# A change to a kernel

A Trainium2 kernel in raw Bass. Each change is traced through the code before it is run; then its result is given, and at the end why.

## The inputs

The reference program's inputs, by name, type and shape:

~~~text
L0_attn_a_x: float32 [4, 512, 512]
L0_attn_a_Wq: float32 [512, 512]
L0_attn_a_Wk: float32 [512, 128]
L0_attn_a_Wv: float32 [512, 128]
L0_attn_a_Wo: float32 [512, 512]
L0_attn_b_Wq: float32 [512, 512]
L0_attn_b_bq: float32 [512]
L0_attn_b_Wk: float32 [512, 512]
L0_attn_b_bk: float32 [512]
L0_attn_b_Wv: float32 [512, 512]
L0_attn_b_bv: float32 [512]
L0_attn_b_Wo: float32 [512, 512]
L0_attn_b_bo: float32 [512]
L0_ffn_gate_q: int32 [1376, 512]
L0_ffn_gate_scale: float32 [1376]
L0_ffn_gate_A: float32 [512, 32]
L0_ffn_gate_B: float32 [32, 1376]
L0_ffn_up_q: int32 [1376, 512]
L0_ffn_up_scale: float32 [1376]
L0_ffn_up_A: float32 [512, 32]
L0_ffn_up_B: float32 [32, 1376]
L0_ffn_down_q: int32 [512, 1376]
L0_ffn_down_scale: float32 [512]
L0_ffn_down_A: float32 [1376, 32]
L0_ffn_down_B: float32 [32, 512]
~~~

## The kernel

This version passes the check below. Parts that the changes do not touch are left out, as marked.

~~~python
from contextlib import ExitStack
import numpy as np
import concourse.bass as bass
from concourse import mybir
F32 = mybir.dt.float32
F32R = mybir.dt.float32r
BF16 = mybir.dt.bfloat16
F16 = mybir.dt.float16
I32 = mybir.dt.int32
ALU = mybir.AluOpType
ACT = mybir.ActivationFunctionType
AX_X = mybir.AxisListType.X
P = 128
BATCH, T, D = 4, 512, 512
NT = T // P
KD = D // P
HEADS, HD = 32, 16
KV_GQA = 8
ROPE_BASE = 500000.0
INTER, RANK = 1376, 32
# ... lines 21 to 24 left out
PARTS = 6
STK = PARTS * HD
MAXROW = STK
ROWS = STK + 4
# ... lines 29 to 31 left out
PAIRS = HEADS // 2
PCOLS = 2 * (512 + 384 + 256 + 128)
class Signal:
    def __init__(self, sem, per_batch, credit=0):
        self.sem, self.per_batch, self.credit = sem, per_batch, credit
    def at(self, b, k):
        return b * self.per_batch + (k + self.credit)
class Phase:
# ... lines 40 to 46 left out
    def __exit__(self, *failed):
        if failed[0] is None:
            with self.nc.Block() as block:
                @block.sync
                def _(sp):
# ... lines 52 to 54 left out
class Ring:
    SLOTS = 3
    def __init__(self, ctx, phase, nc, name, uses):
        self.psum = ctx.enter_context(nc.psum_tensor(f"{name}_ring", [P, self.SLOTS, 1024], F32))
        self.place = {u: (i % self.SLOTS, i // self.SLOTS) for i, u in enumerate(uses)}
# ... lines 60 to 64 left out
    def give_credits(self, eng):
        for s in range(self.SLOTS):
            eng.sem_inc(self.freed[s].sem, 1)
    def take(self, pe, b, use):
        s, n = self.place[use]
        pe.wait_ge(self.freed[s].sem, self.freed[s].at(b, n))
        return self.psum[:, s, :]
# ... lines 72 to 78 left out
    def is_filled(self, use):
        return self.filled[self.place[use][0]].sem
    def is_free(self, use):
        return self.freed[self.place[use][0]].sem
def constants(ctx, nc):
    identf = ctx.enter_context(nc.sbuf_tensor("identf", [P, P], F32))
    identb = ctx.enter_context(nc.sbuf_tensor("identb", [P, P], BF16))
    mask_qk = ctx.enter_context(nc.sbuf_tensor("mask_qk", [P, P], BF16))
    mask_kq = ctx.enter_context(nc.sbuf_tensor("mask_kq", [P, P], BF16))
    made = ctx.enter_context(nc.semaphore("constants_cleared"))
    with nc.Block() as block:
        @block.gpsimd
        def _(pool):
            pool.memset(identf[:], 0.0)
            pool.memset(identb[:], 0.0)
# ... lines 94 to 96 left out
            for m in (identf, identb):
# ... lines 98 to 103 left out
    return identf, identb, mask_qk, mask_kq
class Norm:
    def __init__(self, ctx, phase, nc, name, ring, identf, x_dram, xn=None):
        sb = lambda n, s, d: ctx.enter_context(nc.sbuf_tensor(f"{name}_{n}", s, d))
        sem = lambda n: phase.semaphore(f"{name}_{n}")
        self.ring, self.identf, self.x_dram, self.nc = ring, identf, x_dram, nc
        self.x = sb("x", [P, NT, D], F32)
        self.xn = sb("xn", [P, 2, D], F32) if xn is None else xn
# ... lines 112 to 126 left out
    def credits(self, sp):
        for t in range(NT):
            sp.sem_inc(self.stored[t].sem, 16)
# ... lines 130 to 137 left out
    def statistics(self, dve, b, t):
# ... lines 139 to 141 left out
        dve.sem_inc(self.stats_seen, 1)
# ... lines 143 to 150 left out
    def normalise(self, dve, b, t):
        dve.wait_ge(self.rstd_made.sem, self.rstd_made.at(b, t + 1))
        if t >= 2:
            self.ring.read(dve, b, f"X{t - 2}")
        dve.tensor_scalar(self.xn[:, t % 2, :], self.x[:, t, :], self.mv[:, t, 0:1],
                          self.rstd[:, t:t + 1], ALU.subtract, ALU.mult).then_inc(self.normed.sem, 1)
    def transpose(self, pe, b, t):
        out = self.ring.take(pe, b, f"X{t}")
        pe.wait_ge(self.normed.sem, self.normed.at(b, t + 1))
        for f in range(KD):
            mm = pe.transpose(out[:, f * P:(f + 1) * P], self.xn[:, t % 2, f * P:(f + 1) * P],
                              self.identf[:])
        mm.then_inc(self.ring.is_filled(f"X{t}"), 1)
    def split_hi(self, act, b, t, use="X", done=None):
        dst, done = self.xt, done or self.hi_made
        src = self.ring.read(act, b, f"{use}{t}")[:, 0:D].rearrange("p (f t) -> p f t", f=KD)
        act.copy(dst[:, 0, :, t * P:(t + 1) * P], src).then_inc(done.sem, 1)
    def split_lo(self, dve, b, t, use="X", hi=None):
        hi = hi or self.hi_made
        src = self.ring.read(dve, b, f"{use}{t}")[:, 0:D].rearrange("p (f t) -> p f t", f=KD)
        dve.wait_ge(hi.sem, hi.at(b, t + 1))
        tok = slice(t * P, (t + 1) * P)
        dve.tensor_tensor(self.xt[:, 1, :, tok], src, self.xt[:, 0, :, tok].bitcast(F32), ALU.subtract)\
           .then_inc(self.ring.is_free(f"{use}{t}"), 1)
def passes(pe, out, pairs, start=True, stop=True):
    for i, (w, x) in enumerate(pairs):
        mm = pe.matmul(out, w, x, start=start and i == 0, stop=stop and i == len(pairs) - 1)
    return mm
class Timetable:
    SUB = 5
    def __init__(self, units, plan, head, n_parts):
        self.units, self.n_parts = units, n_parts
        self.cut = self.SUB * (PAIRS // units)
# ... lines 184 to 190 stand in the diff
        body = line(0, self.cut, end) + line(1, 0, self.cut)
        tasks = {}
        for pos, (b, s, i) in enumerate(body):
            tasks[pos] = [(k, b + bb, u, t) for k, bb, u, t in plan.get(s * self.SUB + i, [])]
        self.body = (body, tasks)
        n = end - self.cut
        last = {p: [x for x in tasks[p] if x[1] == 0] for p in range(n)}
        for q, x in enumerate(("C0", "C1", "C2", "C3", "O0", "O1", "O2", "O3")):
            last[n + 1 + q] = [(x[0], 0, 0, int(x[1]))]
        self.tail = (body[:n] + [None] * 10, last)
# ... lines 201 to 209 stand in the diff
class Banks:
    def __init__(self, phase, name, psum, n, table):
        self.psum, self.n, self.filled, self.freed, self.places, self.base = psum, n, [], [], {}, {}
        self.filled = [phase.semaphore(f"{name}_task_bank{i}_filled") for i in range(n)]
        self.freed = [phase.semaphore(f"{name}_task_bank{i}_freed") for i in range(n)]
        before = [0] * n
        for key, region, times in (("head", table.head, 1), ("body", table.body, BATCH - 1),
                                   ("tail", table.tail, 1)):
            names = table.names(region)
            per = [len(range(i, len(names), n)) for i in range(n)]
            self.base[key] = (list(before), per)
            self.places[key] = {u: (i % n, i // n) for i, u in enumerate(names)}
            before = [x + times * p for x, p in zip(before, per)]
# ... lines 223 to 227 left out
    def take(self, pe, where, use):
        bank, n = self._at(where, use)
        pe.wait_ge(self.freed[bank], n + 1)
        return self.psum[:, bank, :]
# ... lines 232 to 238 left out
    def all_emptied(self, eng, where, uses, take=None):
        skip = None if take is None else self.places[where[0]][take][0]
# ... lines 241 to 244 left out
    def is_filled(self, where, use):
        return self.filled[self._at(where, use)[0]]
    def is_free(self, where, use):
        return self.freed[self._at(where, use)[0]]
def attention(nc, phase, name, consts, x_dram, y_dram, w_dram, kv_heads, units, plan, head,
              rope_dram=None, bias_dram=None, biassel_dram=None):
    identf, identb, mask_qk, mask_kq = consts
    rope, biased = rope_dram is not None, bias_dram is not None
    rep = HEADS // kv_heads
    HU, KU = HEADS // units, kv_heads // units
    NQ, NKV = HU * HD, KU * HD
    NU = NQ + 2 * NKV
    OO = units * NU
    WN = OO + D
    NST = HU + KU
    TPARTS = -(-NST // 8)
# ... lines 261 to 266 stand in the diff
    with ExitStack() as ctx:
        sb = lambda n, s, d: ctx.enter_context(nc.sbuf_tensor(f"{name}_{n}", s, d))
        sem = lambda n: phase.semaphore(f"{name}_{n}")
        scores = ctx.enter_context(nc.psum_tensor(f"{name}_scores", [P, 3, EW], F32))
        maxima = ctx.enter_context(nc.psum_tensor(f"{name}_maxima", [P, 2, EW], F32))
        av = ctx.enter_context(nc.psum_tensor(f"{name}_av", [P, EW], F32))
        banks = Banks(phase, name, ctx.enter_context(nc.psum_tensor(f"{name}_tasks", [P, 2, 512], F32)),
                      2, table)
        x = sb("x", [P, NT, D], F32)
# ... lines 276 to 280 left out
        stacks = sb("stacks", [ROWS, 2, NST, T], BF16)
        v = sb("v", [P, 2, NT, KU, VW], BF16)
        staged = sb("staged", [P, NT, NST, PARTS, HD], BF16)
        rest = sb("rest", [P, 2, NU], F32)
        stats = sb("stats", [P, NT, 6], F32)
        mv = sb("mv", [P, NT, 2], F32)
        var = sb("var", [P, NT], F32)
        rstd = sb("rstd", [P, NT], F32)
        power = sb("power", [P, 1], F32)
# ... lines 290 to 301 stand in the diff
            turned = sb("turned", [P, 2, NQ + NKV], F32)
        if biased:
            biasraw, biashi = region[:, 2 * WN:2 * WN + D], region[:, 2 * WN + D:2 * WN + 2 * D]
            selraw = region[:, 2 * WN + 2 * D:2 * WN + 2 * D + (units + 1) * P + 1]
            bias = sb("bias", [P, D], F32R)
            sel = sb("sel", [P, units + 1, P], F32R)
        w_loaded = [sem(f"w{i}_loaded") for i in range(2)]
        w_hi_made, w_lo_made = sem("w_hi_made"), sem("w_lo_made")
        extra_loaded, extra_hi, extra_made = sem("extra_loaded"), sem("extra_hi"), sem("extra_made")
        ones_set, shift_set, bias_cleared = sem("ones_set"), sem("shift_set"), sem("bias_cleared")
        UT = units * NT
# ... lines 313 to 327 left out
        qk_rest = Signal(sem("qk_rest"), UT)
        mid_made = Signal(sem("mid_made"), UT)
        low_made = Signal(sem("low_made"), UT, 2)
        replicated = Signal(sem("replicated"), UT)
        nmax_chain = Signal(sem("nmax_chain"), 3 * PAIRS)
        nmax_split = Signal(sem("nmax_split"), PAIRS)
        SB = [2, 2, 1]
        scores_filled = [Signal(sem(f"scores{i}_filled"), SB[i] * PAIRS) for i in range(3)]
        scores_freed = [Signal(sem(f"scores{i}_freed"), SB[i] * PAIRS, 1) for i in range(3)]
# ... lines 337 to 348 stand in the diff
            return s // STEPS
# ... lines 350 to 372 stand in the diff
            with eng.Fori(0, BATCH - 1) as b:
                part(table.body, ("body", b), b)
            part(table.tail, ("tail", 0), BATCH - 1)
        @block.sync
        def _(sp):
            for i in range(2):
                sp.sem_inc(stored[i].sem, 16)
            for t in range(NT):
                sp.dma_start(x[:, t, :], x_dram[0, t]).then_inc(x_loaded[t].sem, 16)
# ... lines 382 to 395 left out
            def residual(where, b):
# ... lines 397 to 401 left out
                for t in range(NT):
                    banks.emptied(sp, where, ("O", 0, t, 0))
# ... lines 404 to 406 left out
            with sp.Fori(0, BATCH - 1) as b:
                next_tokens(b)
                residual(("body", b), b)
# ... lines 410 to 413 left out
        def _(pool):
            ones_rows = slice(MAXROW, ROWS)
            pool.memset(stacks[ones_rows, :, HU:NST, :], 1.0).then_inc(ones_set, 1)
            pool.wait_ge(ones_set, 1)
            pool.memset(v[:, :, :, :, 3 * HD:3 * HD + 1], 1.0).then_inc(ones_set, 1)
            pool.wait_ge(ones_set, 2)
            def part(region, where, b0):
                for pos, step in enumerate(region[0]):
                    for _, bb, _, t in table.started(region, pos + 2, 0, "X"):
                        pool.wait_ge(var_made.sem, var_made.at(b0 + bb, t + 1))
                        pool.tensor_tensor(rstd[:, t:t + 1], var[:, t:t + 1], power[:], ALU.pow)\
                            .then_inc(rstd_made.sem, 1)
                    for _, bb, u, t in table.started(region, pos, 4 if rope else 3, "P"):
                        k = u * NT + t
                        r = rest[:, k % 2, :]
                        pool.wait_ge(mid_made.sem, mid_made.at(b0 + bb, k + 1))
                        pool.tensor_tensor(staged[:, t, 0:HU, Q_LO, :], split_cols(r[:, 0:NQ]),
                                           staged[:, t, 0:HU, SLOT_MID, :], ALU.subtract)
                        pool.tensor_tensor(staged[:, t, HU:NST, K_LO, :], split_cols(r[:, NQ:NQ + NKV]),
                                           staged[:, t, HU:NST, SLOT_MID, :], ALU.subtract)
                        pool.tensor_tensor(v[:, u % 2, t, :, 2 * HD:3 * HD], split_cols(r[:, NQ + NKV:NU]),
                                           v[:, u % 2, t, :, HD:2 * HD], ALU.subtract)\
                            .then_inc(low_made.sem, 1)
                    if step is not None:
                        bs, s, i = step
                        b = b0 + bs
                        n = SUB * s + i
# ... lines 441 to 447 stand in the diff
        def _(act):
            for sems in (banks.freed, [f.sem for f in scores_freed + maxima_freed]):
# ... lines 450 to 457 stand in the diff
                act.copy(w[:, HI, f, :], wraw[:, f % 2, :]).then_inc(w_hi_made, 1)
            if biased:
                act.wait_ge(extra_loaded, 32)
                act.copy(biashi.bitcast(F32R), biasraw)
                act.copy(sel[:].rearrange("p a n -> p (a n)"), selraw[:, 0:(units + 1) * P])\
                   .then_inc(extra_hi, 1)
                act.wait_ge(extra_made, 1)
            act.wait_ge(w_lo_made, KD)
            def part(region, where, b0):
                for pos, step in enumerate(region[0]):
                    for kind, bb, _, t in table.started(region, pos, 1, "X", "C"):
                        src = banks.read(act, where, (kind, 0, t, 0)).rearrange("p (f t) -> p f t", f=KD)
                        dst, made = (xt, xhi_made) if kind == "X" else (ct, chi_made)
                        act.copy(dst[:, HI, :, t * P:(t + 1) * P], src).then_inc(made.sem, 1)
                    for _, bb, u, t in table.started(region, pos, 1, "P"):
                        psum = banks.read(act, where, ("P", u, t, 0))
                        if not rope:
                            act.copy(staged[:, t, :, SLOT_HI, :], split_cols(psum[:, 0:NQ + NKV]))\
                               .then_inc(qk_hi.sem, 1)
                        act.copy(v[:, u % 2, t, :, 0:HD], split_cols(psum[:, NQ + NKV:NU]))\
                           .then_inc(v_hi.sem, 1)
                    if rope:
                        for _, bb, u, t in table.started(region, pos, 2, "P"):
                            k = u * NT + t
                            act.wait_ge(roped.sem, roped.at(b0 + bb, k + 1))
                            act.copy(staged[:, t, :, SLOT_HI, :], split_cols(rest[:, k % 2, 0:NQ + NKV]))\
                               .then_inc(qk_hi.sem, 1)
                    for _, bb, u, t in table.started(region, pos, 3 if rope else 2, "P"):
                        k = u * NT + t
                        act.wait_ge(qk_rest.sem, qk_rest.at(b0 + bb, k + 1))
                        act.copy(staged[:, t, :, SLOT_MID, :], split_cols(rest[:, k % 2, 0:NQ + NKV]))
# ... lines 489 to 496 stand in the diff
                        b = b0 + bs
# ... lines 498 to 506 stand in the diff
                           .then_inc(scores_freed[sbk].sem, 1)
            whole(act, part)
        @block.vector
        def _(dve):
            dve.memset(power[:], -0.5)
            if biased:
                dve.memset(biasraw, 0.0).then_inc(bias_cleared, 1)
            dve.memset(stacks[MAXROW:ROWS, :, 0:HU, :], SHIFT).then_inc(shift_set, 1)
            for f in range(KD):
# ... lines 516 to 524 left out
            def statistics(b, t):
# ... lines 526 to 528 left out
                dve.sem_inc(stats_seen, 1)
# ... lines 530 to 537 left out
            def rotate(where, b, u, t):
                k, n = u * NT + t, NST
                q = banks.read(dve, where, ("P", u, t, 0))[:, 0:NQ + NKV]
                q = q.rearrange("p (h a d) -> p h a d", a=2, d=HD // 2)
                shape = [P, n, HD // 2]
                ta = turned[:, 0, :].rearrange("p (h a d) -> p h a d", a=2, d=HD // 2)
                tb = turned[:, 1, :].rearrange("p (h a d) -> p h a d", a=2, d=HD // 2)
                dve.wait_ge(low_made.sem, low_made.at(b, k - 1))
                for a in range(2):
                    half = slice(a * HD // 2, (a + 1) * HD // 2)
# ... lines 548 to 553 left out
                dve.tensor_tensor(rest[:, k % 2, 0:NQ + NKV], turned[:, 0, :], turned[:, 1, :],
                                  ALU.add).then_inc(roped.sem, 1)
            def remainder(where, b, u, t):
                k = u * NT + t
                dst = rest[:, k % 2, 0:NQ + NKV]
                if rope:
                    src = dst
                else:
                    src = banks.read(dve, where, ("P", u, t, 0))[:, 0:NQ + NKV]
                    dve.wait_ge(low_made.sem, low_made.at(b, k - 1))
                dve.wait_ge(qk_hi.sem, qk_hi.at(b, k + 1))
                dve.tensor_tensor(split_cols(dst), split_cols(src), staged[:, t, :, SLOT_HI, :],
                                  ALU.subtract).then_inc(qk_rest.sem, 1)
            def value_remainder(where, b, u, t):
                k = u * NT + t
                src = banks.read(dve, where, ("P", u, t, 0))[:, NQ + NKV:NU]
                dve.tensor_tensor(split_cols(rest[:, k % 2, NQ + NKV:NU]), split_cols(src),
                                  v[:, u % 2, t, :, 0:HD], ALU.subtract)\
                   .then_inc(banks.is_free(where, ("P", u, t, 0)), 1)
            def replicate(b, u, t):
                k = u * NT + t
                dve.wait_ge(mid_made.sem, mid_made.at(b, k + 1))
                st = staged[:, t]
                hi, mid = st[:, :, SLOT_HI:SLOT_HI + 1, :], st[:, :, SLOT_MID, :]
                dve.tensor_copy(st[:, 0:HU, 0:2, :], hi[:, 0:HU].broadcast_to([P, HU, 2, HD]))
                dve.tensor_copy(st[:, 0:HU, 4, :], mid[:, 0:HU])
                dve.tensor_copy(st[:, HU:NST, 4:6, :], hi[:, HU:NST].broadcast_to([P, KU, 2, HD]))
                dve.tensor_copy(st[:, HU:NST, 0, :], mid[:, HU:NST]).then_inc(replicated.sem, 1)
            def reduce_max(b, s, k):
                mb, nth = k % 2, MB[k % 2] * s + k // 2
                dve.wait_ge(maxima_filled[mb].sem, maxima_filled[mb].at(b, nth + 1))
                nm, h, src = nmax[:, s % 2], k % 2, maxima[:, mb, :]
                if k < 2:
                    dve.tensor_reduce(nm[:, 0, h:h + 1], src[:, 0:P], AX_X, ALU.max, negate=True)
                    last = dve.tensor_reduce(nm[:, 1, h:h + 1], src[:, P:3 * P], AX_X, ALU.max, negate=True)
                else:
                    qt = 1 + k // 2
                    last = dve.tensor_reduce(nm[:, qt, h:h + 1], src[:, 0:(qt + 1) * P], AX_X, ALU.max,
# ... lines 592 to 599 left out
                dve.wait_ge(nmax_chain.sem, nmax_chain.at(b, 3 * s + 2))
                dve.tensor_copy(np_[:, :, :, 1], nr).then_inc(nmax_chain.sem, 1)
                dve.wait_ge(nmax_chain.sem, nmax_chain.at(b, 3 * s + 3))
                dve.tensor_tensor(np_[:, :, :, 2], nr, np_[:, :, :, 1], ALU.subtract)\
                   .then_inc(nmax_split.sem, 1)
            def max_rows(b, s):
                dve.wait_ge(rows_filled.sem, rows_filled.at(b, s + 1))
                src = av[MAXROW:MAXROW + 3, :].bitcast(BF16)
                h, _, _ = heads(s, 0)
                dve.tensor_copy(stacks[MAXROW:MAXROW + 3, unit(s) % 2, h:h + 2, :],
# ... lines 610 to 622 stand in the diff
            def part(region, where, b0):
                for pos, step in enumerate(region[0]):
                    for _, bb, _, t in table.started(region, pos + 3, 0, "X"):
                        statistics(b0 + bb, t)
                    for _, bb, _, t in table.started(region, pos + 1, 0, "X"):
                        normalise(b0 + bb, t)
                    for kind, bb, _, t in table.started(region, pos, 1, "X", "C"):
                        src = banks.read(dve, where, (kind, 0, t, 0)).rearrange("p (f t) -> p f t", f=KD)
                        dst, made = (xt, xhi_made) if kind == "X" else (ct, chi_made)
                        dve.wait_ge(made.sem, made.at(b0 + bb, t + 1))
                        tok = slice(t * P, (t + 1) * P)
                        dve.tensor_tensor(dst[:, LO, :, tok], src, dst[:, HI, :, tok].bitcast(F32),
                                          ALU.subtract).then_inc(banks.is_free(where, (kind, 0, t, 0)), 1)
                    for _, bb, _, t in table.started(region, pos, 1, "O"):
                        y = banks.read(dve, where, ("O", 0, t, 0))
                        dve.wait_ge(res_loaded[t % 2].sem, res_loaded[t % 2].at(b0 + bb, 16 * (t // 2 + 1)))
                        dve.tensor_tensor(res[:, t % 2, :], y, res[:, t % 2, :], ALU.add)\
                           .then_inc(banks.is_free(where, ("O", 0, t, 0)), 1)
                    for _, bb, u, t in table.started(region, pos, 1, "P"):
                        dve.wait_ge(v_hi.sem, v_hi.at(b0 + bb, u * NT + t + 1))
                        if rope:
                            rotate(where, b0 + bb, u, t)
                        else:
                            remainder(where, b0 + bb, u, t)
                        value_remainder(where, b0 + bb, u, t)
                    if rope:
                        for _, bb, u, t in table.started(region, pos, 2, "P"):
# ... lines 650 to 657 stand in the diff
                            for k in range(6):
# ... lines 659 to 667 stand in the diff
                    b = b0 + bs
                    if i == ROWS_AT and (after := following(region, b, s, 1)) is not None:
                        max_rows(*after)
                    ahead, ks = MAXIMA_AT[i]
                    if (after := following(region, b, s, ahead)) is not None:
                        for k in ks:
# ... lines 674 to 680 stand in the diff
        def _(pe):
            THREE = ((HI, HI), (LO, HI), (HI, LO))
            pe.wait_ge(ones_set, 2)
            pe.wait_ge(shift_set, 1)
            def project(out, src, t, c0, n, bias_row):
                tok = slice(t * P, (t + 1) * P)
                pairs = [(src[:, a, f, tok], w[:, c, f, c0:c0 + n]) for f in range(KD) for a, c in THREE]
                if biased:
                    pairs.append((sel[:, bias_row, :], bias[:, 0:n]))
                return passes(pe, out, pairs)
            def block_scores(out, lhs, rhs, mask, diag):
                pe.matmul(out, lhs, rhs, start=True, stop=False, skip_group_check=True)
                return pe.matmul(out[:, diag:diag + P], identb[:], mask[:], start=False, stop=True,
                                 skip_group_check=True)
            def max_scores(b, s, k):
                mb, nth = k % 2, MB[k % 2] * s + k // 2
                pe.wait_ge(maxima_freed[mb].sem, maxima_freed[mb].at(b, nth))
                st, (h, hk, _) = stacks[:, unit(s) % 2], heads(s, k % 2)
                for qt in ((0, 1) if k < 2 else (1 + k // 2,)):
                    n, at = (qt + 1) * P, P if qt == 1 else 0
                    mm = block_scores(maxima[:, mb, at:at + n], st[0:STK, h, qt * P:(qt + 1) * P],
                                      st[0:STK, hk, 0:n], mask_qk, qt * P)
                mm.then_inc(maxima_filled[mb].sem, 1)
            def max_transposes(b, s):
# ... lines 705 to 707 left out
                for i in range(2):
                    for qt in range(NT):
                        c = i * T + qt * P
                        mm = pe.transpose(out[:, c:c + P], nparts[:, s % 2, qt, i, 0:3], identb[:])
                mm.then_inc(rows_filled.sem, 1)
            def exp_scores(b, s, i):
                sbk, nth = i % 3, SB[i % 3] * s + i // 3
                pe.wait_ge(scores_freed[sbk].sem, scores_freed[sbk].at(b, nth))
# ... lines 716 to 718 left out
                for kb, hh, at in (((0, 0, 0),), ((0, 1, 0),), ((1, 0, 0), (3, 0, 384)),
                                   ((1, 1, 0), (3, 1, 384)), ((2, 0, 0), (2, 1, 256)))[i]:
                    h, hk, _ = heads(s, hh)
                    n = T - kb * P
                    mm = block_scores(scores[:, sbk, at:at + n], st[:, hk, kb * P:(kb + 1) * P],
                                      st[:, h, kb * P:T], mask_kq, 0)
                mm.then_inc(scores_filled[sbk].sem, 1)
            def values(b, s, rows_out):
                if rows_out:
                    pe.wait_ge(rows_made.sem, rows_made.at(b, s + 3))
                pe.wait_ge(plo_made.sem, plo_made.at(b, SUB * (s + 1)))
                pe.wait_ge(av_read.sem, av_read.at(b, s))
                for qt in range(NT):
                    for i in range(2):
                        c = (2 * qt + i) * VW
                        pairs = []
                        for kb in range(qt + 1):
                            at = (i * 512 + qt * P, 1024 + i * 512 + (qt - 1) * P,
                                  2048 + i * 256 + (qt - 2) * P, 1024 + i * 512 + 384)[kb]
                            vh = v[:, unit(s) % 2, kb, heads(s, i)[2], 0:3 * HD + 1]
                            pairs += [(ph[:, s % 2, at:at + P], vh), (pl[:, s % 2, at:at + P], vh)]
                        mm = passes(pe, av[:, c:c + 3 * HD + 1], pairs)
                mm.then_inc(av_made.sem, 1)
            def transposes(where, b, kind, t):
                out = banks.take(pe, where, (kind, 0, t, 0))
                if kind == "X":
                    pe.wait_ge(normed.sem, normed.at(b, t + 1))
                else:
                    pe.wait_ge(ctx_made.sem, ctx_made.at(b, PAIRS))
                src = x if kind == "X" else cx
                for f in range(KD):
                    mm = pe.transpose(out[:, f * P:(f + 1) * P], src[:, t, f * P:(f + 1) * P], identf[:])
                mm.then_inc(banks.is_filled(where, (kind, 0, t, 0)), 1)
            def part(region, where, b0):
                for pos, step in enumerate(region[0]):
                    if step is not None:
                        bs, s, i = step
                        b = b0 + bs
                        exp_scores(b, s, i)
                        if i == TRANSPOSE_AT and (after := following(region, b, s, 1)) is not None:
                            max_transposes(*after)
                        ahead, ks = MAXIMA_AT[i]
                        if (after := following(region, b, s, ahead)) is not None:
                            if 0 in ks and after[1] % STEPS == 0:
                                banks.all_emptied(pe, where, [("T", unit(after[1]), t, p)
# ... lines 764 to 772 stand in the diff
                        elif kind == "P":
                            out = banks.take(pe, where, ("P", u, t, 0))
                            if u == 0:
                                if region is table.head and t == 0:
                                    pe.wait_ge(w_lo_made, KD)
                                    if biased:
                                        pe.wait_ge(extra_made, 1)
# ... lines 780 to 800 stand in the diff
                                                          for t in range(NT) for p in range(TPARTS)])
# ... lines 802 to 808 stand in the diff
            whole(pe, part)
def ffn(nc, phase, name, consts, x_dram, y_dram, gate_dram, up_dram, down_dram, scales_dram, dscale_dram, xa_dram,
        gb_dram, ub_dram, da_dram, db_dram):
    identf = consts[0]
    uses = [f"X{t}" for t in range(NT)] + ["A"]
    for n in range(NI):
        uses += [f"G{n}", f"U{n}"]
    uses += ["Y0", "DA"] + [f"Y{t}" for t in range(1, NT)]
    HI, LO = 0, 1
    with ExitStack() as ctx:
        sb = lambda n, s, d: ctx.enter_context(nc.sbuf_tensor(f"{name}_{n}", s, d))
        sem = lambda n: phase.semaphore(f"{name}_{n}")
# ... lines 821 to 868 left out
        def _(sp):
            norm.credits(sp)
            for i, (_, _, src, c) in enumerate(chunks):
                if i >= 2:
                    sp.wait_ge(raw_used, i - 1)
                sp.dma_start(raw[:, i % 2, 0:c], src).then_inc(raw_loaded[i % 2], 16)
                if i == 1:
# ... lines 876 to 880 left out
                    for r in range(3):
                        q = slice(r * RANK, (r + 1) * RANK)
                        for j, (d, c2) in enumerate(((gb_dram, INTER), (ub_dram, INTER), (db_dram, D))):
# ... lines 884 to 892 left out
        def _(pool):
# ... lines 894 to 902 left out
        def _(act):
            ring.give_credits(act)
            act.sem_inc(hid_lo.sem, 2)
# ... lines 906 to 912 left out
            with act.Fori(0, BATCH) as b:
                for t in range(NT):
                    norm.split_hi(act, b, t)
                def lowrank_hi(use, j, q):
                    src = ring.read(act, b, use)[q * RANK:(q + 1) * RANK, 0:T]
                    for r in range(3):
                        if r != X_LO[j]:
                            last = act.copy(lr_x[j][r * RANK:(r + 1) * RANK, :], src)
# ... lines 921 to 923 left out
                def scale(n, j):
                    r = rows(n)
                    src = ring.read(act, b, f"{'GU'[j]}{n}")[0:r, 0:T]
                    if n >= 1:
                        ring.emptied(act, b, f"{'GU'[j]}{n - 1}")
                    act.activation(scaled[0:r, j, :], src, ACT.Identity, scale=scales[0:r, j, n:n + 1])\
# ... lines 930 to 938 left out
                for n in range(NI + 1):
                    if n < NI:
                        scale(n, 0)
                        scale(n, 1)
# ... lines 943 to 947 left out
        def _(dve):
# ... lines 949 to 967 left out
            for i, (_, dst, _, c) in enumerate(chunks):
                dve.wait_ge(raw_loaded[i % 2], 16 * (i // 2 + 1))
                dve.tensor_scalar(dst, raw[:, i % 2, 0:c], -Q_ZERO, None, ALU.add).then_inc(raw_used, 1)
            with dve.Fori(0, BATCH) as b:
# ... lines 972 to 979 left out
                def lowrank_lo(use, j, q):
                    src = ring.read(dve, b, use)[q * RANK:(q + 1) * RANK, 0:T]
                    hi = q * RANK
                    return dve.tensor_tensor(lr_x[j][X_LO[j] * RANK:(X_LO[j] + 1) * RANK, :], src,
# ... lines 984 to 987 left out
                def add_lowrank(n, j):
                    r = rows(n)
                    src = ring.read(dve, b, f"{'GU'[j]}{n}")[0:r, T:2 * T]
# ... lines 991 to 994 left out
                    dve.tensor_tensor(dst, src, scaled[0:r, j, :], ALU.add)\
# ... lines 996 to 1022 left out
        def _(pe):
            THREE = ((HI, HI), (LO, HI), (HI, LO))
            with pe.Fori(0, BATCH) as b:
# ... lines 1026 to 1028 left out
                out = ring.take(pe, b, "A")
                for t in range(NT):
                    ring.emptied(pe, b, f"X{t}")
                passes(pe, out[0:2 * RANK, 0:T], [(xa[:, a, f, :], xt[:, c, f, :])
                                                  for f in range(KD) for a, c in THREE])\
                    .then_inc(ring.is_filled("A"), 1)
                pe.wait_ge(raw_used, len(chunks))
                pe.wait_ge(b_made, 3)
                for n in range(NI):
                    r = rows(n)
                    cols = slice(n * P, n * P + r)
                    for j in range(2):
                        out = ring.take(pe, b, f"{'GU'[j]}{n}")
                        passes(pe, out[0:r, 0:T], [(codes[:, j, f, cols], xt[:, c, f, :])
# ... lines 1043 to 1045 left out
                        passes(pe, out[0:r, T:2 * T], [(lr_b[j][:, cols], lr_x[j][:])])\
                            .then_inc(ring.is_filled(f"{'GU'[j]}{n}"), 1)
# ... lines 1048 to 1055 left out
                def down_lowrank(out, t):
                    passes(pe, out[:, D:2 * D], [(lr_x[2][:, t * P:(t + 1) * P], lr_b[2][:])])\
                        .then_inc(ring.is_filled(f"Y{t}"), 1)
                y0 = ring.take(pe, b, "Y0")
                down(y0, 0, range(NI))
                out = ring.take(pe, b, "DA")
                passes(pe, out[0:RANK, 0:T], [(da[0:rows(n), a, n, :], ht[0:rows(n), c, n, :])
                                              for n in range(NI) for a, c in THREE])\
                    .then_inc(ring.is_filled("DA"), 1)
                y1 = ring.take(pe, b, "Y1")
# ... lines 1066 to 1069 left out
                for t in range(2, NT):
                    out = ring.take(pe, b, f"Y{t}")
                    down(out, t, range(NI))
                    down_lowrank(out, t)
def program(nc, d):
    with ExitStack() as ctx:
        mid = [nc.dram_tensor(f"mid{i}", (BATCH, NT, P, D), F32, kind="Internal").ap() for i in range(3)]
# ... lines 1077 to 1081 left out
        with Phase(nc) as phase:
            ffn(nc, phase, "f1", consts, mid[0], mid[1], *feed)
        with Phase(nc) as phase:
            attention(nc, phase, "ab", consts, mid[1], mid[2], d["wb"], HEADS, UNITS_B, PLAN_B, HEAD_B,
                      bias_dram=d["bias"], biassel_dram=d["biassel"])
        with Phase(nc) as phase:
            ffn(nc, phase, "f2", consts, mid[2], d["y"], *feed)
def timed(*tasks):
    plan = {}
    for j, kind, bb, u, t in tasks:
# ... lines 1092 to 1114 stand in the diff
    *[(7 + 2 * t, "P", 0, 0, t) for t in range(NT)],
    *[(14 + 2 * t, "T", 0, 0, t) for t in range(NT)],
)
def kernel(**inputs):
    import concourse.bacc as bacc
    from concourse.bass_utils import run_bass_kernel_spmd
    a = {k.removeprefix("L0_"): np.asarray(v) for k, v in inputs.items()}
    def by_feature(w):
        n = -(-w.shape[0] // P)
        w = np.pad(w, ((0, n * P - w.shape[0]), (0, 0)))
        return np.ascontiguousarray(w.reshape(n, P, -1).transpose(1, 0, 2))
    inv = (1.0 / np.float32(ROPE_BASE) ** (np.arange(0, HD, 2, dtype=np.float32) / np.float32(HD)))
# ... lines 1127 to 1129 left out
    trig = trig.reshape(NT, P, 2 * HD).transpose(1, 0, 2).reshape(P, -1)
# ... lines 1131 to 1163 left out
    for key, v in arrays.items():
        v = np.ascontiguousarray(v)
        feed[f"in_{key}"] = v
        d[key] = nc.dram_tensor(f"in_{key}", v.shape, mybir.dt.from_np(v.dtype), kind="ExternalInput").ap()
    d["y"] = nc.dram_tensor("out_y", (BATCH, NT, P, D), F32, kind="ExternalOutput").ap()
# ... lines 1169 to 1171 left out
~~~

## The check

Each version is built for the chip and then run in the instruction-level simulator with its race detector on. The run must end, and the outputs must be finite and agree with the reference within bounds. A version can fail by a data race, a semaphore race, a deadlock, NaN or inf, wrong values, a read of memory that it has not written, or a refusal by the build. The simulator fills memory that was never written with NaN and refuses most reads of bytes that still belong to an earlier tile.

## Change 1, to the kernel above

~~~diff
--- before.py
+++ after.py
@@ -184,7 +184,7 @@
         end = self.SUB * PAIRS
         line = lambda b, lo, hi: [(b, j // self.SUB, j % self.SUB) for j in range(lo, hi)]
         self.plan = plan
-        pure = max(head) + 3
+        pure = max(head) + n_parts + 2
         self.head = ([None] * pure + line(0, 0, self.cut), dict(head))
         self.head[1].update({pure + j: [(k, bb, u, t) for k, bb, u, t in plan.get(j, []) if bb == 0]
                              for j in range(self.cut)})
@@ -201,9 +201,12 @@
     def names(self, region):
         out = []
         for pos in range(len(region[0])):
-            for kind, bb, u, t in region[1].get(pos, []):
-                out += [(kind, u, t, p) for p in range(self.n_parts if kind == "T" else 1)]
+            out += [(kind, u, t, 0) for kind, _, u, t in region[1].get(pos, []) if kind != "T"]
+            out += [("T", u, t, p) for _, u, t, p in self.turned(region, pos)]
         return out
+    def turned(self, region, pos, lag=0):
+        return [(bb, u, t, p) for p in range(self.n_parts)
+                for _, bb, u, t in self.started(region, pos, lag + p, "T")]
     @staticmethod
     def started(region, pos, lag, *kinds):
         return [x for x in region[1].get(pos - lag, []) if x[0] in kinds]
@@ -261,6 +264,7 @@
     STEPS = PAIRS // units
     SUB = Timetable.SUB
     EW = 512
+    NPF = 5
     table = Timetable(units, plan, head, TPARTS)
     HI, LO = 0, 1
     SLOT_HI, SLOT_MID, Q_LO, K_LO = 2, 3, 5, 1
@@ -290,12 +294,12 @@
         nmax = sb("nmax", [P, 2, NT, 2], F32)
         nrest = sb("nrest", [P, 2, NT, 2], F32)
         nparts = sb("nparts", [P, 2, NT, 2, 4], BF16)
-        osum = sb("osum", [P, 2, 8, HD], F32)
+        osum = sb("osum", [P, 8, HD], F32)
         rden = sb("rden", [P, 2, 8], F32)
-        region = sb("region", [P, 4 * EW + 2 * PCOLS], F32)
-        pf = region[:, 0:4 * EW].rearrange("p (i n) -> p i n", i=4)
-        ph = region[:, 4 * EW:4 * EW + PCOLS].bitcast(F16).rearrange("p (i n) -> p i n", i=2)
-        pl = region[:, 4 * EW + PCOLS:].bitcast(F16).rearrange("p (i n) -> p i n", i=2)
+        region = sb("region", [P, NPF * EW + 2 * PCOLS], F32)
+        pf = region[:, 0:NPF * EW].rearrange("p (i n) -> p i n", i=NPF)
+        ph = region[:, NPF * EW:NPF * EW + PCOLS].bitcast(F16).rearrange("p (i n) -> p i n", i=2)
+        pl = region[:, NPF * EW + PCOLS:].bitcast(F16).rearrange("p (i n) -> p i n", i=2)
         wraw = region[:, 0:2 * WN].rearrange("p (i n) -> p i n", i=2)
         if rope:
             trig = sb("trig", [P, NT, 2, HD], F32)
@@ -337,12 +341,12 @@
         MB = [3, 3]
         maxima_filled = [Signal(sem(f"maxima{i}_filled"), MB[i] * PAIRS) for i in range(2)]
         maxima_freed = [Signal(sem(f"maxima{i}_freed"), MB[i] * PAIRS, 1) for i in range(2)]
-        plo_made = Signal(sem("plo_made"), SUB * PAIRS, 4)
+        plo_made = Signal(sem("plo_made"), SUB * PAIRS, NPF)
         av_made = Signal(sem("av_made"), PAIRS, 2)
         av_read = Signal(sem("av_read"), PAIRS, 3)
         rows_filled = Signal(sem("rows_filled"), PAIRS)
         rows_made = Signal(sem("rows_made"), PAIRS)
-        ctx_made = Signal(sem("ctx_made"), PAIRS)
+        ctx_made = Signal(sem("ctx_made"), PAIRS, 1)
         def split_cols(ap):
             return ap.rearrange("p (h d) -> p h d", d=HD)
         def unit(s):
@@ -350,23 +354,21 @@
         def heads(s, i):
             h = 2 * (s % STEPS) + i
             return h, HU + h // rep, h // rep
-        ACT_PARTS = [tuple(p for p in range(TPARTS) if p % 2 == 1) for t in range(NT)]
-        DVE_PARTS = [tuple(p for p in range(TPARTS) if p % 2 == 0) for t in range(NT)]
         def stack_out(copy, eng, where, u, t, p):
             n = min(8, NST - 8 * p)
             src = banks.read(eng, where, ("T", u, t, p)).bitcast(BF16)[0:STK, 0:n * P]
             copy(stacks[0:STK, u % 2, 8 * p:8 * p + n, t * P:(t + 1) * P],
                  src.rearrange("p (h t) -> p h t", t=P)).then_inc(banks.is_free(where, ("T", u, t, p)), 1)
-        MAXIMA_AT = ((1, (5,)), (1, ()), (2, (0, 1)), (2, (2, 3)), (2, (4,)))
-        TRANSPOSE_AT, ROWS_AT, VALUES_AT, FINISH_AT = 1, 2, 3, 4
+        MAXIMA_AT = ((1, (4, 5)), (1, ()), (2, ()), (2, (0, 1)), (2, (2, 3)))
+        TRANSPOSE_AT, ROWS_AT, VALUES_AT, FINISH_AT = 2, 3, 4, 0
         def following(region, b, s, ahead):
             if s + ahead < PAIRS:
                 return b, s + ahead
             return (b + 1, s + ahead - PAIRS) if region is table.body else None
-        def preceding(region, b, s):
-            if s >= 1:
-                return b, s - 1
-            return (b - 1, PAIRS - 1) if region is table.body else None
+        def preceding(region, b, s, back):
+            if s >= back:
+                return b, s - back
+            return (b - 1, s - back + PAIRS) if region is table.body else None
         block = ctx.enter_context(nc.Block())
         def whole(eng, part):
             part(table.head, ("head", 0), 0)
@@ -441,7 +443,7 @@
                         cols = slice(i * EW, (i + 1) * EW)
                         sbk, nth = i % 3, SB[i % 3] * s + i // 3
                         pool.wait_ge(scores_freed[sbk].sem, scores_freed[sbk].at(b, nth + 1))
-                        pool.tensor_tensor(pl[:, s % 2, cols], pf[:, n % 4, :], ph[:, s % 2, cols],
+                        pool.tensor_tensor(pl[:, s % 2, cols], pf[:, n % NPF, :], ph[:, s % 2, cols],
                                            ALU.subtract).then_inc(plo_made.sem, 1)
             whole(pool, part)
         @block.scalar
@@ -450,8 +452,9 @@
                 for one in sems:
                     act.sem_inc(one, 1)
             act.sem_inc(av_read.sem, 3)
+            act.sem_inc(ctx_made.sem, 1)
             act.sem_inc(low_made.sem, 2)
-            act.sem_inc(plo_made.sem, 4)
+            act.sem_inc(plo_made.sem, NPF)
             act.sem_inc(av_made.sem, 2)
             for f in range(KD):
                 act.wait_ge(w_loaded[f % 2], 16 * (f // 2 + 1))
@@ -489,8 +492,8 @@
                         banks.emptied(act, where, ("P", u, t, 0))
                         act.copy(v[:, u % 2, t, :, HD:2 * HD], split_cols(rest[:, k % 2, NQ + NKV:NU]))\
                            .then_inc(mid_made.sem, 1)
-                    for _, bb, u, t in table.started(region, pos, 1, "T"):
-                        for p in ACT_PARTS[t]:
+                    for _, u, t, p in table.turned(region, pos, 1):
+                        if p % 2 == 1:
                             stack_out(act.copy, act, where, u, t, p)
                     if step is not None:
                         bs, s, i = step
@@ -498,9 +501,9 @@
                         n = SUB * s + i
                         sbk, nth = i % 3, SB[i % 3] * s + i // 3
                         cols = slice(i * EW, (i + 1) * EW)
-                        act.wait_ge(plo_made.sem, plo_made.at(b, n - 3))
+                        act.wait_ge(plo_made.sem, plo_made.at(b, n + 1 - NPF))
                         act.wait_ge(scores_filled[sbk].sem, scores_filled[sbk].at(b, nth + 1))
-                        act.activation(pf[:, n % 4, :], scores[:, sbk, :], ACT.Exp, scale=0.25)
+                        act.activation(pf[:, n % NPF, :], scores[:, sbk, :], ACT.Exp, scale=0.25)
                         if i == 0:
                             act.wait_ge(av_made.sem, av_made.at(b, s - 1))
                         act.activation(ph[:, s % 2, cols], scores[:, sbk, :], ACT.Exp, scale=0.25)\
@@ -610,13 +613,14 @@
                                 src.rearrange("p (h t) -> p h t", t=T)).then_inc(rows_made.sem, 1)
             def finish(b, s):
                 dve.wait_ge(av_made.sem, av_made.at(b, s + 1))
+                dve.wait_ge(ctx_made.sem, ctx_made.at(b, s))
                 a = av[:, 0:8 * VW].rearrange("p (g c) -> p g c", c=VW)
-                dve.tensor_reduce(osum[:, s % 2], a[:, :, 0:3 * HD].rearrange("p g (s d) -> p g d s", s=3),
+                dve.tensor_reduce(osum[:], a[:, :, 0:3 * HD].rearrange("p g (s d) -> p g d s", s=3),
                                   AX_X, ALU.add)
                 dve.reciprocal(rden[:, s % 2, :], a[:, :, 3 * HD]).then_inc(av_read.sem, 1)
                 dve.wait_ge(av_read.sem, av_read.at(b, s + 1))
                 dst = cx[:, :, 2 * s * HD:(2 * s + 2) * HD].rearrange("p t (h d) -> p t h d", d=HD)
-                src = osum[:, s % 2].rearrange("p (t h) d -> p t h d", h=2)
+                src = osum[:].rearrange("p (t h) d -> p t h d", h=2)
                 rd = rden[:, s % 2, :].rearrange("p (t h) -> p t h", h=2).unsqueeze(3)\
                     .broadcast_to([P, NT, 2, HD])
                 dve.tensor_tensor(dst, src, rd, ALU.mult).then_inc(ctx_made.sem, 1)
@@ -650,8 +654,8 @@
                             remainder(where, b0 + bb, u, t)
                     for _, bb, u, t in table.started(region, pos, 4 if rope else 3, "P"):
                         replicate(b0 + bb, u, t)
-                    for _, bb, u, t in table.started(region, pos, 1, "T"):
-                        for p in DVE_PARTS[t]:
+                    for _, u, t, p in table.turned(region, pos, 1):
+                        if p % 2 == 0:
                             stack_out(dve.tensor_copy, dve, where, u, t, p)
                     if step is None:
                         if region is table.head and region[0][pos + 1] is not None:
@@ -659,9 +663,10 @@
                                 reduce_max(0, 0, k)
                             split_max(0, 0)
                             max_rows(0, 0)
-                            for k in range(5):
+                            for k in range(4):
                                 reduce_max(0, 1, k)
                         if region is table.tail and region[0][pos - 1] is not None:
+                            finish(b0, PAIRS - 2)
                             finish(b0, PAIRS - 1)
                         continue
                     bs, s, i = step
@@ -674,7 +679,7 @@
                             reduce_max(*after, k)
                             if k == 5:
                                 split_max(*after)
-                    if i == FINISH_AT and (before := preceding(region, b, s)) is not None:
+                    if i == FINISH_AT and (before := preceding(region, b, s, 2)) is not None:
                         finish(*before)
             whole(dve, part)
         @block.tensor
@@ -764,9 +769,9 @@
                                                               for t in range(NT) for p in range(TPARTS)])
                             for k in ks:
                                 max_scores(*after, k)
-                        if i == VALUES_AT and (before := preceding(region, b, s)) is not None:
+                        if i == VALUES_AT and (before := preceding(region, b, s, 1)) is not None:
                             values(*before, following(region, b, s, 1) is not None)
-                    for kind, bb, u, t in table.started(region, pos, 0, "X", "C", "P", "O", "T"):
+                    for kind, bb, u, t in table.started(region, pos, 0, "X", "C", "P", "O"):
                         bt = b0 + bb
                         if kind in "XC":
                             transposes(where, bt, kind, t)
@@ -780,21 +785,21 @@
                                 banks.all_emptied(pe, where, [("X", 0, t, 0)], take=("P", u, t, 0))
                             project(out[:, 0:NU], xt, t, u * NU, NU, u)\
                                 .then_inc(banks.is_filled(where, ("P", u, t, 0)), 1)
-                        elif kind == "O":
+                        else:
                             out = banks.take(pe, where, ("O", 0, t, 0))
                             banks.all_emptied(pe, where, [("C", 0, t, 0)], take=("O", 0, t, 0))
                             project(out, ct, t, OO, D, units)\
                                 .then_inc(banks.is_filled(where, ("O", 0, t, 0)), 1)
-                        else:
+                    for bb, u, t, p in table.turned(region, pos):
+                        if p == 0:
                             k = u * NT + t
-                            pe.wait_ge(replicated.sem, replicated.at(bt, k + 1))
-                            pe.wait_ge(low_made.sem, low_made.at(bt, k + 1))
-                            for p in range(TPARTS):
-                                out = banks.take(pe, where, ("T", u, t, p)).bitcast(BF16)
-                                for h in range(min(8, NST - 8 * p)):
-                                    src = staged[:, t, 8 * p + h].rearrange("p s d -> p (s d)")
-                                    mm = pe.transpose(out[0:STK, h * P:(h + 1) * P], src, identb[:])
-                                mm.then_inc(banks.is_filled(where, ("T", u, t, p)), 1)
+                            pe.wait_ge(replicated.sem, replicated.at(b0 + bb, k + 1))
+                            pe.wait_ge(low_made.sem, low_made.at(b0 + bb, k + 1))
+                        out = banks.take(pe, where, ("T", u, t, p)).bitcast(BF16)
+                        for h in range(min(8, NST - 8 * p)):
+                            src = staged[:, t, 8 * p + h].rearrange("p s d -> p (s d)")
+                            mm = pe.transpose(out[0:STK, h * P:(h + 1) * P], src, identb[:])
+                        mm.then_inc(banks.is_filled(where, ("T", u, t, p)), 1)
                     if step is None:
                         if region is table.head and region[0][pos + 1] is not None:
                             banks.all_emptied(pe, where, [("T", 0, t, p)
@@ -802,7 +807,7 @@
                             for k in range(6):
                                 max_scores(0, 0, k)
                             max_transposes(0, 0)
-                            for k in range(5):
+                            for k in range(4):
                                 max_scores(0, 1, k)
                         if region is table.tail and region[0][pos - 1] is not None:
                             values(b0, PAIRS - 1, False)
@@ -1092,23 +1097,23 @@
         plan.setdefault(j, []).append((kind, bb, u, t))
     return plan
 UNITS_A, UNITS_B = 2, 4
-OUTPUT = [(j, "C", -1, 0, t) for t, j in enumerate((5, 6, 7, 8))]
+OUTPUT = [(j, "C", -1, 0, t) for t, j in enumerate((6, 7, 8, 9))]
 PLAN_A = timed(
-    *[(j, "P", 0, 1, t) for t, j in enumerate((3, 10, 15, 21))], *OUTPUT,
-    *[(j, "T", 0, 1, t) for t, j in enumerate((8, 16, 22, 28))],
-    *[(j, "O", -1, 0, t) for t, j in enumerate((12, 13, 18, 19))],
-    *[(j, "X", 1, 0, t) for t, j in enumerate((43, 44, 45, 46))],
-    *[(j, "P", 1, 0, t) for t, j in enumerate((48, 53, 58, 62))],
-    *[(j, "T", 1, 0, t) for t, j in enumerate((54, 59, 64, 68))],
+    *[(j, "P", 0, 1, t) for t, j in enumerate((4, 10, 15, 20))], *OUTPUT,
+    *[(j, "T", 0, 1, t) for t, j in enumerate((11, 17, 22, 27))],
+    *[(j, "O", -1, 0, t) for t, j in enumerate((14, 19, 24, 29))],
+    *[(j, "X", 1, 0, t) for t, j in enumerate((42, 43, 44, 45))],
+    *[(j, "P", 1, 0, t) for t, j in enumerate((47, 51, 55, 59))],
+    *[(j, "T", 1, 0, t) for t, j in enumerate((53, 57, 61, 65))],
 )
 PLAN_B = timed(
-    *[(20 * (u - 1) + j, "P", 0, u, t) for u in range(1, 4) for t, j in enumerate((3, 4, 5, 6))],
+    *[(20 * (u - 1) + j, "P", 0, u, t) for u in range(1, 4) for t, j in enumerate((4, 5, 6, 7))],
     *OUTPUT,
-    *[(20 * (u - 1) + j, "T", 0, u, t) for u in range(1, 4) for t, j in enumerate((7, 8, 9, 10))],
-    *[(j, "O", -1, 0, t) for t, j in enumerate((15, 16, 17, 18))],
-    *[(j, "X", 1, 0, t) for t, j in enumerate((55, 56, 57, 58))],
-    *[(60 + j, "P", 1, 0, t) for t, j in enumerate((3, 4, 5, 6))],
-    *[(60 + j, "T", 1, 0, t) for t, j in enumerate((7, 8, 9, 10))],
+    *[(20 * (u - 1) + j, "T", 0, u, t) for u in range(1, 4) for t, j in enumerate((9, 10, 11, 11))],
+    *[(j, "O", -1, 0, t) for t, j in enumerate((13, 14, 15, 16))],
+    *[(j, "X", 1, 0, t) for t, j in enumerate((53, 54, 55, 56))],
+    *[(60 + j, "P", 1, 0, t) for t, j in enumerate((4, 5, 6, 7))],
+    *[(60 + j, "T", 1, 0, t) for t, j in enumerate((9, 10, 11, 11))],
 )
 HEAD_A = HEAD_B = timed(
     *[(3 + t, "X", 0, 0, t) for t in range(NT)],
~~~

### Trace

1. The hunks, in order.
 - `pure = max(head) + n_parts + 2`: head length.
 - `names`, `turned`: bank numbering of T parts, now one part per position.
 - `NPF = 5`; `region`, `pf`, `ph`, `pl`: SBUF offsets. `osum` loses its two slots.
 - `plo_made` credit NPF; `ctx_made` credit 1.
 - `ACT_PARTS`/`DVE_PARTS` removed; `MAXIMA_AT`, `TRANSPOSE_AT` to `FINISH_AT`; `preceding` gains `back`.
 - Pool: `pf[:, n % NPF, :]`. ACT: credits, `turned(region, pos, 1)`, the `plo_made` wait.
 - DVE: `finish` waits `ctx_made`; `range(4)`; two tail finishes; `preceding(..., 2)`.
 - PE: `values`, T parts through `turned`, `range(4)`.
 - `OUTPUT`, `PLAN_A`, `PLAN_B`: new positions.

2. Bank numbering. Does `names` follow PE issue order? PE walks `started(region, pos, 0, "X", "C", "P", "O")`, then `turned(region, pos)`; `names` appends non-T in plan order, then the same `turned`. Both orders agree. For A, HU=16, KU=4, NST=20, TPARTS=3. T at 27 gives parts at 27, 28, 29, drained at 30; the unit-1 emptied check comes at s=6, i=3, j=33. For B, NST=16, TPARTS=2: T at 11 gives parts at 11 and 12. No part crosses the cut (40 in A, 20 in B). Parity p still selects ACT or DVE. This closes.

3. The `pf` ring. ACT waits `plo_made.at(b, n + 1 - NPF)` = 80b+n+1. Slot n%5 was last read by the Pool subtract n-5, after which the count is 5+80b+(n-4) = 80b+n+1. At n=0 the credit of 5 covers it; n=40 needs 41; n=79 needs 80. Since 80 % 5 = 0, slots stay aligned across batches. `values` waits 5+80b+5(s+1), all five pieces of s. Closed.

4. `osum` with one slot. May reduce s overwrite what multiply s-1 still reads? The multiply increments `ctx_made`; before the reduce, DVE waits `ctx_made.at(b, s)` = 16b+s+1, which is the credit plus all earlier multiplies. At s=0, b=0 it is 1, from ACT's `act.sem_inc(ctx_made.sem, 1)`. PE's `ctx_made.at(b, PAIRS)` = 16b+17 is reached after pair 15. Closed by the new wait.

5. `av` sharing. In step s PE does `max_transposes(s+1)` at i=2 and `values(s-1)` at i=4; DVE does `max_rows(s+1)` at i=3, and `finish(s-2)` at i=0. `values(s-1)` waits `rows_made` 16b+s+2, produced one substep earlier, and `av_read` for `finish(s-2)`, four substeps earlier. `finish(s-2)` needs `values(s-2)` from i=4 of the preceding step. ACT's `av_made.at(b, s-1)` = 16b+s+1 also needs just that. The waits at the top of `max_transposes` are left out, but the relative order of transposes, values and finishes per pair is the old one. The tail's two finishes cover pairs 14 and 15. No cycle is visible here.

6. Maxima. The head does pair 0 fully and pair 1 for k=0..3, on PE and DVE alike. At s=0, i=0 both do pair 1 k=4,5, then DVE `split_max`; i=3 and i=4 do pair 2 k=0..3. Counts per bank stay 3 per pair. PE's k=4 waits for the reduce of k=2, issued one substep earlier. This holds at s=7 too, and at s=14 in the body, where pair 16 becomes pair 0 of b+1.

7. `PLAN_A` positions. X for the next batch moves from 43..46 to 42..45. With `cut = 5 * (16 // 2)` = 40, the body begins at j=40, so X t=0..3 sit at body positions 2, 3, 4, 5. The lookahead users are DVE `started(region, pos + 3, 0, "X")` for `statistics`, Pool `pos + 2` for `rstd`, DVE `pos + 1` for `normalise`. Does the lookahead of 3 reach position 2? The loop is `for pos, step in enumerate(region[0])`, starting at 0, so its first lookup is `region[1].get(3)`. Position 2 would need pos = -1. Nothing issues `statistics` for t=0 of the next batch. The old position 3 was exactly the first reachable.
 Could another region supply it? The head dictionary and the body's first half cover bb=0 and bb=1 as planned: the head filters `if bb == 0`, and its own X at 3+t belongs to batch 0. The body's end has j up to 39, with no X. So one of four statistics is missing in every body trip. B's X at 53 is position 33, which is unaffected.

8. Counts in the first body trip (b=0, X of batch 1). After the head, four statistics have run. `var_made` waits are of the form `at(b0 + bb, t + 1)`; its declaration is left out, but with four per batch (the head's X tasks) Pool asks 5, 6, 7, 8. DVE supplies only three more, for t=1, 2, 3: total 7. Pool's t=0 request of 5 is met by t=1's statistic, so rstd 0 would come from the stale `var[:, 0:1]`. Pool's request of 8, for t=3 at Pool position 3, has no producer in this trip.
 DVE cannot proceed to another trip: `normalise(1, 3)`, at DVE position 4, depends on the `rstd` that Pool cannot make, or, without a wait there, PE and Pool still stall. Pool stuck at position 3 also stops its `plo_made` increments, so ACT stops at its `plo_made` wait five substeps later, and PE follows through `scores_freed`. All engines end waiting.

9. Could something else show first? `normalise(1, 0)` would use `x[:, 0, :]` at DVE position 1. The `x_loaded` wait is probably in `statistics`, whose opening lines are left out; if so, the skipped call also drops DVE's own wait for the DMA that refills tile 0. The Trainium skill's DMA page says DMAs from one engine do not complete in FIFO order, so whether waiting for tile 1 orders tile 0 is open here. If it does not, that would be a data race.
 However, `statistics` is a chain of dependent VectorE operations, and the skill's VectorE page says a same-engine read-after-write needs a semaphore; `dve.sem_inc(stats_seen, 1)` follows three unseen lines. If that internal wait counts by batch and tile as `nmax_chain.at` does, `statistics(1, 1)` at position 0 asks one more than has been produced and DVE stops there, before `normalise(1, 0)` is issued. These lines are unseen, so either order is possible.

10. Space. `region` grows by 512 fp32 (2048 bytes) and `osum` shrinks by 8*16*4 = 512 bytes per partition, a net 1536 bytes. The total cannot be formed from the printed lines. The bitcast offsets remain whole fp32 words.

11. Weighing. Bank order, `pf`, `osum`, `av` and maxima close. The X move in `PLAN_A` loses a statistic, so the counts fall one short in the first body trip: a stall on every schedule. The possibly unordered access to tile 0 is the rival, dependent on unseen lines. A hang is forecast, with the data race second.

Verdict before the run: it deadlocks (chance of passing: 4 in 100).

### Result

The version deadlocked.

~~~text
DeadlockException: Deadlock detected!
simulate(): machine quiescent with 7 timeline(s) still parked — deadlock:
  Core 0: DVE waits for an instruction of its own.
  The program has branches, so an instruction said to be still to come may never run.
  Core 0: DVE is stuck at I-2490 (EventSemaphore, just before kernel.py:533): aa_stats_made (Sem123) is 5 and must be >= 6. DVE I-2484 (BNStats, kernel.py:530) adds 1 on each pass of its loop, and DVE is stuck in that loop at I-2490; 2 more instructions would add to it.
  Core 0: SP is stuck at I-159 (DMACopy, kernel.py:406): aa_task_bank1_freed (Sem104) is 19 and must be >= 34. ACT I-1197 (TensorCopy, kernel.py:360) would add 1, but comes 67 instructions after I-1071, where ACT is stuck; 25 more instructions would add to it.
  Core 0: PE is stuck at I-4846 (EventSemaphore, just before kernel.py:716): aa_av_read (Sem153) is 9 and must be >= 10. DVE I-2525 (Reciprocal, kernel.py:620) would add 1, but comes 16 instructions after I-2490, where DVE is stuck; 25 more instructions would add to it.
  Core 0: PL is stuck at I-344 (TensorTensor, kernel.py:426): aa_var_made (Sem126) is 4 and must be >= 5. DVE I-2493 (TensorScalarPtr, kernel.py:535) would add 1, but comes 2 instructions after I-2490, where DVE is stuck; 2 more instructions would add to it.
  Core 0: ACT is stuck at I-1071 (TensorCopy, kernel.py:474): aa_task_bank0_filled (Sem101) is 18 and must be >= 19. PE I-4870 (Matmult, kernel.py:755) would add 1, but comes 14 instructions after I-4846, where PE is stuck; 25 more instructions would add to it.
~~~

## Trying a fix

Step 7 of the trace found this fault. DVE has `aa_stats_made` at 5 where 6 is needed: four head statistics plus the first increment of `statistics(1, 1)`, whose wait counts the skipped tile 0. `PLAN_A` must keep every X at body position 3 or later.

~~~diff
--- before.py
+++ after.py
@@ -1103,5 +1103,5 @@
     *[(j, "T", 0, 1, t) for t, j in enumerate((11, 17, 22, 27))],
     *[(j, "O", -1, 0, t) for t, j in enumerate((14, 19, 24, 29))],
-    *[(j, "X", 1, 0, t) for t, j in enumerate((42, 43, 44, 45))],
+    *[(j, "X", 1, 0, t) for t, j in enumerate((43, 44, 45, 46))],
     *[(j, "P", 1, 0, t) for t, j in enumerate((47, 51, 55, 59))],
     *[(j, "T", 1, 0, t) for t, j in enumerate((53, 57, 61, 65))],
~~~

X at 43 is body position 3, so position 0 issues its statistic and all four are counted. X at 46 is drained at 47, where P t=0 is projected; that P needs only X t=0, and the head already puts P one position after the last X. Bank names are rebuilt from the plan and space is unchanged. The risk is a fault in later body or tail steps that the stall hid; none is found in printed lines. Chance of passing: 88 in 100.

The patched version passed the check.

The run confirms that the missing `statistics` call for t=0 was what stalled the program; the patched version was not run on a chip. It cures the fault and adds no wait. It gives up the earlier X positions and leaves one position from the last X to P t=0, where the change had two; P and T keep the change's positions. `PLAN_B` needs no mending, as X at 53 is body position 33. That the wait counts the skipped tile 0 rests on left-out lines.

## Why change 1 failed

The rule comes from the code: each lookahead is tied to a position of the same region, and the loop starts at 0, so a task prepared with `pos + 3` needs position 3 or later. Before the change the first X stood at 43, which is exactly position 3; nothing else protected it. A chip would hang too: the missing increment is absent from the program (not run).

The trace in hindsight. The forecast was right. Step 7 decided it, with the missing `statistics` call found from the printed lookaheads.

Step 8 is false in its course. "DVE supplies only three more, for t=1, 2, 3: total 7": `aa_var_made` is still 4. "Pool's t=0 request of 5 is met by t=1's statistic": that request is the one Pool is stuck on. "Pool stuck at position 3": it is at position 0, where pos + 2 = 2. DVE does not get as far as `normalise(1, 3)` at position 4 either: it stops at position 0. "ACT stops at its `plo_made` wait" and "PE follows through `scores_freed`": ACT waits for `aa_task_bank0_filled` 19, PE for `aa_av_read` 10.

Step 9 rested on left-out lines, but its second reading is the reported one. The result settles its race doubt for this run: DVE never reaches `normalise(1, 0)`.

To carry over. When a plan moves a task towards the start of a loop region, check that its new position there is at least the largest lookahead (here `pos + 3`) with which any engine prepares that task, since an earlier position silently drops the preparing call.
